# A change to a kernel

A Trainium2 kernel in Tile for eight cores. Each change is traced through the code before it is run; then its result is given, and at the end why.

## The reference

~~~python
import numpy as np
import jax
import jax.numpy as jnp
def _softmax(x, axis=-1):
    return jax.nn.softmax(x, axis=axis)
def _gelu(x):
    return jax.nn.gelu(x, approximate=True)
def _silu(x):
    return jax.nn.silu(x)
def _sigmoid(x):
    return jax.nn.sigmoid(x)
def _layernorm(x, axis=-1, eps=1e-5):
    m = jnp.mean(x, axis=axis, keepdims=True)
    v = jnp.var(x, axis=axis, keepdims=True)
    return (x - m) / jnp.sqrt(v + eps)
def _scatter_add(tgt, idx, src, axis=0):
    return tgt.at[idx].add(src)
def _segment_sum(src, seg, n):
    return jax.ops.segment_sum(src, seg, n)
kernel_name = 'mk_rec_standalone_d1_rec_c916c6'
def setup_float32(seed: int = 0):
    np.random.seed(seed)
    _w = jnp.asarray
    def _rec_inputs():
        import jax
        import jax.numpy as jnp
        _rk = jax.random.key(0)
        r_embedded_features = -0.000611745 + 1.00059 * jax.random.normal(jax.random.fold_in(_rk, 1), (1024, 39, 16), jnp.float32)
        return r_embedded_features
    r_embedded_features = _rec_inputs()
    def _L0_rec_setup():
        import jax, jax.numpy as jnp
        import numpy as np
        B, F0, D = (4096, 39, 16)
        CIN = [128, 128, 128]
        def _cin_layer(X0, Xi, W, b):
            H = W.shape[0]
            F0_, Fi = (X0.shape[1], Xi.shape[1])
            Wr = W.reshape(H, F0_, Fi)
            return jnp.einsum('hjk,bjd,bkd->bhd', Wr, X0, Xi) + b[None, :, None]
        key = jax.random.key(0)
        ks = jax.random.split(key, 4)
        x = jax.random.normal(ks[0], (B, F0, D), dtype=jnp.float32)
        fields = [F0] + CIN
        inp = {'embedded_features': x}
        for i in range(len(CIN)):
            cin = F0 * fields[i]
            cout = fields[i + 1]
            kw = jax.random.fold_in(ks[1], i)
            inp[f'W{i}'] = jax.random.normal(kw, (cout, cin), dtype=jnp.float32) / np.sqrt(cin)
            inp[f'b{i}'] = jnp.zeros((cout,), dtype=jnp.float32)
        return inp
    _L0_rec_all = _L0_rec_setup()
    _L0_rec_in = {k: v for k, v in _L0_rec_all.items() if k in ('W0', 'b0', 'W1', 'b1', 'W2', 'b2', )}
    del _L0_rec_all
    return {
        "r_embedded_features": r_embedded_features,
        "L0_rec_W0": _L0_rec_in["W0"],
        "L0_rec_b0": _L0_rec_in["b0"],
        "L0_rec_W1": _L0_rec_in["W1"],
        "L0_rec_b1": _L0_rec_in["b1"],
        "L0_rec_W2": _L0_rec_in["W2"],
        "L0_rec_b2": _L0_rec_in["b2"],
    }
def reference_float32(r_embedded_features, L0_rec_W0, L0_rec_b0, L0_rec_W1, L0_rec_b1, L0_rec_W2, L0_rec_b2):
    import jax
    import jax.numpy as jnp
    def _L0_rec_ref(embedded_features, W0, b0, W1, b1, W2, b2):
        import jax, jax.numpy as jnp
        import numpy as np
        B, F0, D = (4096, 39, 16)
        CIN = [128, 128, 128]
        def _cin_layer(X0, Xi, W, b):
            H = W.shape[0]
            F0_, Fi = (X0.shape[1], Xi.shape[1])
            Wr = W.reshape(H, F0_, Fi)
            return jnp.einsum('hjk,bjd,bkd->bhd', Wr, X0, Xi) + b[None, :, None]
        X0 = embedded_features
        Ws = [(W0, b0), (W1, b1), (W2, b2)]
        Xi = X0
        res = []
        for W, b in Ws:
            Xi = _cin_layer(X0, Xi, W, b)
            res.append(Xi.sum(axis=2))
        return jnp.concatenate(res, axis=1)
    y = _L0_rec_ref(r_embedded_features, L0_rec_W0, L0_rec_b0, L0_rec_W1, L0_rec_b1, L0_rec_W2, L0_rec_b2)
    return y
_drawn_inputs = setup_float32
def setup_float32(seed=0):
    import zlib
    import numpy as np
    out = dict(_drawn_inputs(seed))
    spreads = {'L0_rec_b0': (0.0, 0.1), 'L0_rec_b1': (0.0, 0.1), 'L0_rec_b2': (0.0, 0.1)}
    factors = {}
    for name, (base, spread) in spreads.items():
        noise = np.random.default_rng([zlib.crc32(name.encode()), seed]).standard_normal(out[name].shape)
        drawn = base * np.exp(spread * noise) if base else spread * noise
        out[name] = jnp.asarray(drawn.astype(out[name].dtype))
    for name, factor in factors.items():
        out[name] = (out[name] * factor).astype(out[name].dtype)
    return out
def setup_inputs():
    return {k: jnp.asarray(v).astype(jnp.bfloat16) for k, v in setup_float32(0).items()}
def reference(**inputs):
    out = reference_float32(**{k: v.astype(jnp.float32) for k, v in inputs.items()})
    return jax.tree.map(lambda v: v.astype(jnp.bfloat16), out)
~~~

## The kernel

This version passes the check below.

~~~python
from contextlib import ExitStack
import concourse.bass as bass
from concourse import mybir
from concourse.masks import make_identity
BF = mybir.dt.bfloat16
F32 = mybir.dt.float32
ACTF = mybir.ActivationFunctionType
MULT = mybir.AluOpType.mult
ADD = mybir.AluOpType.add
ET = mybir.EngineType
AXX = mybir.AxisListType.X
F = 39
D = 16
H = 128
P = 128
NB = [16, 32, 32, 32, 16]
NC = len(NB)
B0 = [sum(NB[:c]) for c in range(NC)]
BL = B0[-1]
PEB = (0, 1, 2, 3, 4)
XR = 59
def input_shard_spec():
    return {"r_embedded_features": (("core_a", "core_b", "hbm"), None, None),
            "L0_rec_W2": (("core_a", "core_b", "hbm"), None)}
def view(ap, dims, off=0, parts=None, p0=0):
    p = ap.ap[0]
    return bass.AP(ap.tensor, ap.offset + p0 * p[0] + off, [[p[0], parts or p[1]]] + [list(x) for x in dims])
def kernel(tc, ins, outs):
    nc = tc.nc
    x0 = ins["r_embedded_features"]
    w0, w1, w2 = (ins["L0_rec_W%d" % i] for i in range(3))
    b0, b1, b2 = (ins["L0_rec_b%d" % i] for i in range(3))
    out = outs[0]
    with (
        tc.tile_pool(name="const", bufs=1) as cst,
        tc.tile_pool(name="zp", bufs=4) as zp,
        tc.tile_pool(name="bp", bufs=2) as bp,
        tc.tile_pool(name="ps", bufs=2, space=bass.MemoryType.PSUM) as ps,
        tc.tile_pool(name="ps1", bufs=1, space=bass.MemoryType.PSUM) as ps1,
        tc.tile_pool(name="dr", bufs=1, space=bass.MemoryType.DRAM) as dr,
        ExitStack() as ms,
    ):
        ms.enter_context(tc.manual_schedule(engines={ET.PE, ET.DVE, ET.Activation, ET.SP}))
        def ctile(shape, dt, name):
            return cst.tile(shape, dt, name=name)
        wb = ctile([P, 58, F], BF, "wb")
        w1n = bp.tile([P, F * H], BF, name="w1n", tag="wn", bufs=1)
        bb = ctile([P, 3], BF, "bb")
        w0v = w0[:, :].rearrange("h (j k) -> h j k", j=F)
        def load_w1(a, b):
            nc.sync.dma_start(out=w1n[:, a * H:b * H], in_=w1[:, a * H:b * H])
        xt0 = ctile([P, 256], BF, "xt0")
        xt = ctile([F, 2048], BF, "xt")
        xs = dr.tile([XR, 2048], BF, name="xs")
        x0v = x0[:, :, :].rearrange("b j d -> j b d")
        def load_x(dst, r0, r1, ba, bb_):
            nc.sync.dma_start(out=dst[r0:r1, ba * D:bb_ * D].rearrange("p (b d) -> p b d", d=D),
                              in_=x0v[r0 % F:r0 % F + r1 - r0, ba:bb_, :])
        nc.vector.memset(xt0[64:P, :], 0.0)
        load_x(xt0, 0, F, 0, NB[0])
        load_x(xt0, F, 64, 0, NB[0])
        nc.sync.dma_start(out=wb[:, 0:F, :], in_=w0v)
        nc.sync.dma_start(out=wb[:, F:58, :], in_=w0v[:, 0:58 - F, :])
        e1_ = B0[2]
        load_x(xs, 0, F, 0, e1_)
        load_x(xs, F, XR, 0, e1_)
        ident = ctile([P, P], BF, "ident")
        make_identity(nc, ident[:])
        load_w1(36, 39)
        load_w1(0, 12)
        for i, b in enumerate((b0, b1, b2)):
            nc.gpsimd.dma_start(out=bb[:, i:i + 1], in_=b[:].unsqueeze(1))
        bxs = []
        for bias in (b1, b2):
            t = ctile([P, H], BF, "bx%d" % len(bxs))
            v = bias[:]
            nc.sync.dma_start(out=t[:], in_=bass.AP(v.tensor, v.offset, [[0, P], [1, H]]))
            bxs.append(t)
        b1x, b2w = bxs
        load_w1(12, 20)
        wz = ctile([P, 512], BF, "wz")
        nc.vector.memset(wz[:], 0.0)
        def warm(k, n=512):
            wp = ps1.tile([P, 512], F32, name="wp", tag="acc1")
            for _ in range(k):
                nc.tensor.matmul(wp[:, 0:n], lhsT=wz[:, 0:P], rhs=wz[:, 0:n], start=True, stop=True)
        warm(5)
        idd = ctile([P, 59], BF, "idd")
        nc.vector.tensor_copy(out=idd[:, 0:F], in_=ident[:, 0:F])
        nc.vector.tensor_copy(out=idd[:, F:59], in_=ident[:, 0:59 - F])
        sel = ctile([P, 8, 3, F], BF, "sel")
        nc.vector.tensor_copy(out=sel[:, 7, :, :], in_=view(ident[:], [[0, 3], [1, F]]))
        nc.vector.tensor_copy(out=sel[:, 0:7, :, :], in_=view(idd[:], [[3, 7], [1, 3], [1, F]]))
        rsel = ctile([P, 4, 4, 32], BF, "rsel")
        mask = ctile([P, 8], F32, "mask")
        mask2 = ctile([P, 2], F32, "mask2")
        xq = ctile([P, 16, 40], BF, "xq")
        e1 = ctile([P, P], BF, "e1")
        e16 = ctile([P, P], BF, "e16")
        bf = ctile([P, 3], F32, "bf")
        b2x = ctile([P, 1], F32, "b2x")
        for r in range(4):
            nc.scalar.copy(out=rsel[:, r, :, :], in_=view(ident[:], [[0, 4], [4, 32]], r))
        nc.gpsimd.memset(xq[:, :, 39:40], 1.0)
        for t, val in ((e1, 1.0), (e16, float(D))):
            nc.gpsimd.memset(t[:], 0.0)
            nc.gpsimd.memset(t[0:1, :], val)
        def small_consts():
            nc.vector.tensor_reduce(out=mask[:], in_=ident[:].rearrange("p (b d) -> p b d", d=D), axis=AXX, op=ADD)
            nc.vector.tensor_reduce(out=mask2[:], in_=mask[:].rearrange("p (q e) -> p e q", e=2), axis=AXX, op=ADD)
            nc.vector.tensor_scalar_mul(out=b2x[:], in0=bf[:, 2:3], scalar1=16.0)
        wa = ctile([P, F, 58], BF, "wa")
        nc.gpsimd.tensor_copy(out=wa[:, :, F:58], in_=wb[:, 0:F, 0:58 - F])
        ws = ctile([P, 7, 3, F], BF, "ws")
        w0t = ctile([117, 7, H], BF, "w0t")
        def w0_add(eng, a, b):
            ns = 3 if b < 7 else 2
            eng.tensor_tensor(out=ws[:, a:b, 0:ns, :], in0=view(wa[:], [[3, b - a], [1, ns], [59, F]], 3 * a),
                                    in1=view(wb[:], [[3 * F, b - a], [F, ns], [F + 1, F]], 3 * F * a), op=ADD)
        def w0_tr():
            tpw = ps1.tile([117, 7, H], BF, name="tpw", tag="res")
            for t in range(7):
                m = 117 if t < 6 else 78
                nc.tensor.transpose(tpw[0:m, t, :], view(ws[:], [[1, m]], t * 117), ident[:])
            nc.scalar.copy(out=w0t[:, 0:3, :], in_=tpw[:, 0:3, :])
            nc.vector.tensor_copy(out=w0t[:, 3:6, :], in_=tpw[:, 3:6, :])
            nc.scalar.copy(out=w0t[0:78, 6, :], in_=tpw[0:78, 6, :])
        ar = ctile([117, 2048], BF, "ar")
        xsv = xs[:, :]
        XW = xsv.ap[0][0]
        def xsrc(dims, off):
            return bass.AP(xsv.tensor, xsv.offset + off, [list(x) for x in dims])
        def load_bt(c):
            n, o = NB[c] * D, B0[c] * D
            bt = bp.tile([117, 7, n], BF, name="bt", tag="bt")
            nc.sync.dma_start(out=ar[:, o:o + n], in_=xsrc([[0, 3], [XW, F], [1, n]], o))
            for s in range(3):
                nt = 7 if s < 2 else 6
                nc.sync.dma_start(out=bt[s * F:(s + 1) * F, 0:nt, :], in_=xsrc([[XW, F], [3 * XW, nt], [1, n]], o + s * XW))
            return bt
        def load_xr_nat(c, xr=None):
            n, o = NB[c] * D, B0[c] * D
            xr = xr or bp.tile([P, 12, n], BF, name="xr", tag="xr")
            nc.sync.dma_start(out=xr[:, 9:12, :], in_=xsrc([[0, 128], [XW, 3], [1, n]], o + 36 * XW))
            return xr
        def load_xg(c, xr, g, eng=None):
            n, o = NB[c] * D, B0[c] * D
            (eng or nc.sync).dma_start(out=xr[:, g, :], in_=xsrc([[XW, 4], [0, 32], [1, n]], o + 4 * g * XW))
        def load_xr(c, xr, ga, gb, eng=None):
            n, o = NB[c] * D, B0[c] * D
            for j in range(4):
                (eng or nc.sync).dma_start(out=xr[32 * j:32 * j + 32, ga:gb, :],
                                           in_=xsrc([[0, 32], [4 * XW, gb - ga], [1, n]], o + (4 * ga + j) * XW))
        w1t = ctile([P, F, H], BF, "w1t")
        w2t = ctile([P, F, H], BF, "w2t")
        w2p = ctile([P, 5, H], BF, "w2p")
        w2m = ctile([P, 624], BF, "w2m")
        def w2_load():
            v = w2[:, :]
            nc.sync.dma_start(out=w2p[0:112, :, :], in_=bass.AP(v.tensor, v.offset, [[640, 7], [F * H, 16], [1, 640]]))
            nc.sync.dma_start(out=w2p[112:128, 0:4, :], in_=w2[:, 35 * H:39 * H])
        def w2_share():
            tpw = ps.tile([P, 624], BF, name="tpw3", tag="t")
            for b in range(5):
                m = 128 if b < 4 else 112
                nc.tensor.transpose(tpw[:, b * 128:b * 128 + m], w2p[0:m, b, :], ident[0:m, 0:m])
            nc.scalar.copy(out=w2m[:], in_=tpw[:])
            return gather(w2m[:], 624, "w2g")
        def w2_place(w2g, b):
            na = 8 if b < 4 else 7
            nc.scalar.copy(out=view(w2t[:], [[5 * H, na], [16, 8], [1, 16]], b * H),
                           in_=view(w2g[:], [[16, na], [624, 8], [1, 16]], b * 128))
        def prep_w(dst, i0, srcs, eng=0):
            for q in range(0, len(srcs), 8):
                n = min(8, len(srcs) - q)
                tpw = ps.tile([P, 8, H], BF, name="tpw2", tag="t")
                for i in range(n):
                    nc.tensor.transpose(tpw[:, i, :], srcs[q + i], ident[:])
                if eng:
                    nc.vector.tensor_copy(out=dst[:, i0 + q:i0 + q + n, :], in_=tpw[:, 0:n, :])
                else:
                    nc.scalar.copy(out=dst[:, i0 + q:i0 + q + n, :], in_=tpw[:, 0:n, :])
        def w1g(g):
            return [view(w1n[:], [[4, 128]], 4 * g * H + r) for r in range(4)]
        x1 = ctile([P, 2048], BF, "x1")
        def l1_mm(acc, z, m, a, b):
            for t in range(a, b):
                nc.tensor.matmul(acc[:], lhsT=w0t[0:m, t, :], rhs=z[0:m, t - a, :], start=(t == 0), stop=(t == 6))
        def rep_x1(c):
            n, o = NB[c] * D, B0[c] * D
            xk = bp.tile([P, 4, n], BF, name="xk", tag="xk")
            for r in range(4):
                rp = ps.tile([P, n], F32, name="rp", tag="g" if r < 2 else "t")
                nc.tensor.matmul(rp[:], lhsT=view(rsel[:], [[1, 128]], r * 128), rhs=x1[:, o:o + n], start=True, stop=True)
                nc.scalar.copy(out=xk[:, r, :], in_=rp[:])
            return xk
        def x1_evac(c, acc):
            n, o = NB[c] * D, B0[c] * D
            nc.scalar.activation(out=x1[:, o:o + n], in_=acc[:], func=ACTF.Identity, bias=bf[:, 0:1])
        nps = []
        xq_evac = []
        def l1_first():
            n = NB[0] * D
            ap_ = ps.tile([117, n], F32, name="selp", tag="g")
            nc.tensor.matmul(ap_[:], lhsT=view(sel[:], [[1, 117]], 7 * 117), rhs=xt0[:], start=True, stop=True)
            nc.scalar.copy(out=ar[:, 0:n], in_=ap_[:])
            nc.scalar.copy(out=wa[:, :, 0:F], in_=wb[:, 0:F, :])
            for g in range(3):
                load_xg(0, xr[0], g)
            load_xr(0, xr[0], 3, 9, nc.gpsimd)
            load_w1(20, 36)
            zs = []
            for q in range(4):
                a, b = 2 * q, min(2 * q + 2, 7)
                m = 117 if b < 7 else 78
                bq = ps.tile([117, 2, n], F32, name="selp", tag=("acc2", "g")[q % 2])
                for t in range(a, b):
                    nc.tensor.matmul(bq[0:m, t - a, :], lhsT=view(sel[:], [[1, m]], t * 117), rhs=xt0[:],
                                     start=True, stop=True)
                z = ctile([117, 2, n], BF, "z0%d" % q)
                nc.vector.tensor_tensor(out=z[0:m, 0:b - a, :], in0=bq[0:m, 0:b - a, :],
                                        in1=view(ar[:], [[0, b - a], [1, n]], 0, parts=m), op=MULT)
                zs.append((z, m, a, b))
            warm(1)
            nc.vector.memset(view(wb[:], [[F + 1, F]]), 0.0)
            w0_add(nc.vector, 0, 6)
            w0_add(nc.gpsimd, 6, 7)
            w0_tr()
            nc.vector.tensor_copy(out=bf[:], in_=bb[:])
            np0 = ps.tile([P, 2, n], F32, name="np0", tag="acc2")
            for i in range(2):
                nc.tensor.matmul(np0[:, i, :], lhsT=view(ident[:], [[0, 128]], 36 + i),
                                 rhs=xt0[:], start=True, stop=True)
            prep_w(w1t, 36, [view(w1n[:], [[1, 128]], j * H) for j in (36, 37, 38)])
            prep_w(w1t, 0, w1g(0), 1)
            acc = ps1.tile([P, n], F32, name="acc1", tag="acc1")
            for z, m, a, b in zs:
                l1_mm(acc, z, m, a, b)
            x1_evac(0, acc)
            np1 = ps.tile([P, n], F32, name="np1", tag="t")
            nc.tensor.matmul(np1[:], lhsT=view(ident[:], [[0, 128]], 38), rhs=xt0[:], start=True, stop=True)
            small_consts()
            zn = zp.tile([P, 3, n], BF, name="zs", tag="zs", bufs=4)
            nc.vector.tensor_tensor(out=zn[:, 0:2, :], in0=np0[:], in1=view(x1[:], [[0, 2], [1, n]], 0), op=MULT)
            nc.vector.tensor_tensor(out=zn[:, 2, :], in0=np1[:], in1=x1[:, 0:n], op=MULT)
            xk = bp.tile([P, 4, n], BF, name="xk", tag="xk")
            for h in range(2):
                rp = ps.tile([P, 2, n], F32, name="rp", tag="g")
                for r in range(2):
                    nc.tensor.matmul(rp[:, r, :], lhsT=view(rsel[:], [[1, 128]], (2 * h + r) * 128), rhs=x1[:, 0:n],
                                     start=True, stop=True)
                nc.scalar.copy(out=xk[:, 2 * h:2 * h + 2, :], in_=rp[:])
            nps.append(zn)
            return xk
        def layer1(c, bt, mid=None):
            n, o = NB[c] * D, B0[c] * D
            acc = ps1.tile([P, n], F32, name="acc1", tag="acc1")
            for a, b in ((0, 2), (2, 4), (4, 6), (6, 7)) if c == 1 else ((0, 3), (3, 6), (6, 7)):
                m = 117 if b < 7 else 78
                z = zp.tile([P, b - a, n], BF, name="zl", **(dict(tag="z") if c == 1 or b < 7 else dict(tag="zs", bufs=4)))
                nc.vector.tensor_tensor(out=z[0:m, :, :], in0=bt[0:m, a:b, :],
                                        in1=view(ar[:], [[0, b - a], [1, n]], o, parts=m), op=MULT)
                l1_mm(acc, z, m, a, b)
            if mid:
                mid()
            x1_evac(c, acc)
            if c == 1:
                return None
            xd = dr.tile([P, n], BF, name="xd%d" % c)
            nc.sync.dma_start(out=xd[:, :], in_=x1[:, o:o + n])
            xk = bp.tile([P, 4, n], BF, name="xk", tag="xk")
            xdv = xd[:, :]
            nc.sync.dma_start(out=xk[:], in_=bass.AP(xdv.tensor, xdv.offset, [[0, 4], [4 * n, 32], [1, 4 * n]]))
            return xk
        x2t = ctile([P, 16, P], BF, "x2t")
        G = ctile([P, 40, P], BF, "G")
        G4 = ctile([P, 40, NB[-1]], BF, "G4")
        nc.gpsimd.memset(G[:, :, BL:P], 0.0)
        def l2_acc(c):
            n, ng = NB[c] * D, NB[c] // 8
            if c == NC - 1:
                accs = [ps.tile([P, H], F32, name="acc2", tag="acc2")[:], ps1.tile([P, H], F32, name="acc2b", tag="acc1")[:]]
                for a in accs:
                    nc.tensor.matmul(a, lhsT=e1[:], rhs=b1x[:], start=True, stop=False)
                return accs
            acc = ps.tile([P, n], F32, name="acc2", tag="acc2")
            if c in PEB:
                nc.tensor.matmul(acc[:], lhsT=e1[:], rhs=view(b1x[:], [[0, ng], [1, H]]), start=True, stop=False)
            return [acc[:, i * H:(i + 1) * H] for i in range(ng)] + [acc[:]]
        def l2_mm(c, acc, k, z, stop, groups=None):
            ng = NB[c] // 8
            for i in groups or range(ng):
                nc.tensor.matmul(acc[i], lhsT=z[:, i * H:(i + 1) * H], rhs=w1t[:, k, :],
                                 start=False,
                                 stop=stop and (i == ng - 1 or c == NC - 1))
        def nat_z(c, xr, eng):
            n, o = NB[c] * D, B0[c] * D
            if eng is nc.vector:
                z = zp.tile([P, 3, n], BF, name="zs", tag="zs", bufs=4)
                eng.tensor_tensor(out=z[:], in0=xr[:, 9:12, :], in1=view(x1[:], [[0, 3], [1, n]], o), op=MULT)
            else:
                z = zp.tile([P, 3, n], BF, name="nz", tag="nz", bufs=1)
                for i in range(3):
                    eng.tensor_tensor(out=z[:, i, :], in0=xr[:, 9 + i, :], in1=x1[:, o:o + n], op=MULT)
            return z
        def l2_nat(c, acc, z):
            for i in range(3):
                l2_mm(c, acc, 36 + i, z[:, i, :], False)
        def l2_unit(c, acc, xr, xk, r, ga, gb, last=False):
            n = NB[c] * D
            z = zp.tile([P, gb - ga, n], BF, name="z", tag="z")
            nc.vector.tensor_tensor(out=z[:], in0=xr[:, ga:gb, :], in1=view(xk[:], [[0, gb - ga], [1, n]], r * n), op=MULT)
            if last and c == NC - 1:
                for i in range(NB[c] // 8):
                    for g in range(ga, gb):
                        l2_mm(c, acc, 4 * g + r, z[:, g - ga, :], g == gb - 1, [i])
            else:
                for g in range(ga, gb):
                    l2_mm(c, acc, 4 * g + r, z[:, g - ga, :], last and g == gb - 1)
        def l2_gz(c, xr, xk, g):
            n = NB[c] * D
            z = zp.tile([P, 4, n], BF, name="zs", tag="zs", bufs=4)
            nc.vector.tensor_tensor(out=z[:], in0=xk[:], in1=view(xr[:], [[0, 4], [1, n]], g * n), op=MULT)
            return z
        def l2_g(c, acc, xr, xk, g, last=False, z=None):
            if z is None:
                z = l2_gz(c, xr, xk, g)
            for r in range(4):
                l2_mm(c, acc, 4 * g + r, z[:, r, :], last and r == 3)
        def l2_end(c, acc):
            t0 = B0[c] // 8
            if c not in PEB:
                nc.vector.tensor_tensor(out=x2t[:, t0:t0 + NB[c] // 8, :], in0=acc[-1],
                                        in1=view(b1x[:], [[0, NB[c] // 8], [1, H]]), op=ADD)
            elif c < NC - 1:
                nc.scalar.copy(out=x2t[:, t0:t0 + NB[c] // 8, :], in_=acc[-1])
            else:
                for i in range(NB[c] // 8):
                    nc.scalar.copy(out=x2t[:, t0 + i, :], in_=acc[i])
        bd = ctile([P, 16, 2, 40], BF, "bd")
        def prep_bd_x():
            tpx = ps1.tile([P, 16, 40], BF, name="tpx", tag="res")
            for t in range(16):
                nc.tensor.transpose(tpx[:, t, 0:F], xt[0:F, t * 128:(t + 1) * 128], ident[0:F, 0:F])
            return lambda: nc.scalar.copy(out=xq[:, :, 0:F], in_=tpx[:, :, 0:F])
        def prep_bd(a, b_):
            for b in range(a, b_):
                nc.scalar.activation(out=bd[:, :, b, :], in_=xq[:], func=ACTF.Copy, scale=mask2[:, b:b + 1])
        def gram_g(c):
            nt, t0 = NB[c] // 8, B0[c] // 8
            gps = [ps.tile([P, nt, 2, 40], F32, name="gp", tag=("g", "t")[i % 2]) for i in range(4)]
            for t in range(nt):
                for i in range(4):
                    nc.tensor.matmul(gps[i][:, t, :, :], lhsT=x2t[32 * i:32 * i + 32, t0 + t, :],
                                     rhs=bd[32 * i:32 * i + 32, t0 + t, :, :], start=True, stop=True)
            for i in range(4):
                dst = view(G[:], [[8, nt], [1, 2], [P, 40]], B0[c] + 2 * i)
                if c == NC - 1:
                    dst = view(G4[:], [[8, nt], [1, 2], [NB[c], 40]], 2 * i)
                if c == NC - 1 and i % 2 == 1 or c == NC - 2 and i == 3:
                    pend.append((dst, gps[i]))
                else:
                    nc.scalar.copy(out=dst, in_=gps[i][:])
        pend = []
        def flush():
            for dst, gp in pend:
                nc.vector.tensor_copy(out=dst, in_=gp[:])
            pend.clear()
        r0s = ctile([P, P], BF, "r0s")
        r0t = ctile([P, 32, D - 2], F32, "r0t")
        def r0_sum(a, b):
            v = x1[:, a * D:b * D].rearrange("p (b d) -> p b d", d=D)
            w = D // 2
            while w:
                t = r0s[:, a:b].unsqueeze(2) if w == 1 else r0t[:, 0:b - a, D - 2 * w:D - w]
                nc.gpsimd.tensor_tensor(out=t, in0=v[:, :, 0:w], in1=v[:, :, w:2 * w], op=ADD)
                v, w = t, w // 2
        def gather(src, w, name):
            every = ctile([src.shape[0], 8, w], BF, name)
            with tc.collective(replica_groups=[list(range(8))], shared_outs=[every[:]], sems=1) as cc:
                (recv,) = cc.sems
                inc = cc.remote_dma_broadcast_einops(every[:], src, remote_sem=recv, repeat="R p f -> S p R f")
                cc.wait_inc(recv, inc, acquire=[every[:]])
            return every
        outv = out[:, :].rearrange("(r b) h -> b r h", r=8)
        xr = {0: bp.tile([P, 12, NB[0] * D], BF, name="xr", tag="xr")}
        xk = {0: l1_first()}
        bt = load_bt(1)
        xr[1] = bp.tile([P, 12, NB[1] * D], BF, name="xr", tag="xr")
        load_x(xs, 0, F, e1_, P)
        load_x(xs, F, XR, e1_, P)
        load_xr(1, xr[1], 0, 6)
        load_xr(1, xr[1], 6, 9)
        load_xr_nat(1, xr[1])
        acc = l2_acc(0)
        for i in range(3):
            l2_mm(0, acc, 36 + i, nps[0][:, i, :], False)
        prep_w(w1t, 4, w1g(1) + w1g(2))
        prep_w(w1t, 12, w1g(3) + w1g(4))
        l2_g(0, acc, xr[0], xk[0], 0)
        l2_g(0, acc, xr[0], xk[0], 1)
        l2_g(0, acc, xr[0], xk[0], 2)
        l2_g(0, acc, xr[0], xk[0], 3)
        prep_w(w1t, 20, w1g(5) + w1g(6))
        l2_g(0, acc, xr[0], xk[0], 4)
        prep_w(w1t, 28, w1g(7) + w1g(8))
        z5 = l2_gz(0, xr[0], xk[0], 5)
        layer1(1, bt)
        bt = load_bt(2)
        nc.sync.dma_start(out=xt[:], in_=xs[0:F, :])
        w2_load()
        l2_g(0, acc, xr[0], xk[0], 5, z=z5)
        l2_g(0, acc, xr[0], xk[0], 6)
        xk[1] = rep_x1(1)
        l2_g(0, acc, xr[0], xk[0], 7)
        l2_g(0, acc, xr[0], xk[0], 8, True)
        l2_end(0, acc)
        prev = acc
        for c in range(1, NC):
            acc = l2_acc(c)
            def unit(u):
                if c <= 2 or c == 3 and u == 0:
                    l2_unit(c, acc, xr[c], xk[c], u, 0, 5)
                    l2_unit(c, acc, xr[c], xk[c], u, 5, 9, u == 3)
                else:
                    l2_unit(c, acc, xr[c], xk[c], u, 0, 9, u == 3)
            if c == NC - 1:
                r0_sum(B0[c - 1], B0[c])
                r0_sum(BL, P)
                rb = ctile([P, 2, H], BF, "rb")
            else:
                r0_sum(B0[c - 1], B0[c])
            if c > 1:
                l2_nat(c, acc, nz)
            if c + 1 < NC:
                xr[c + 1] = load_xr_nat(c + 1)
                load_xr(c + 1, xr[c + 1], 0, 9)
                if c + 2 < NC:
                    bt_next = load_bt(c + 2)
            if c == 1:
                for ga in (0, 3, 6):
                    l2_unit(c, acc, xr[c], xk[c], 0, ga, ga + 3)
                l2_nat(c, acc, nat_z(c, xr[c], nc.vector))
                l2_unit(c, acc, xr[c], xk[c], 1, 0, 3)
            if c + 1 < NC:
                xk[c + 1] = layer1(c + 1, bt)
                if c + 2 < NC:
                    bt = bt_next
            if c + 1 < NC:
                nz = nat_z(c + 1, xr[c + 1], nc.gpsimd)
            if c > 1:
                unit(0)
                l2_end(c - 1, prev)
            if c == 1:
                l2_unit(c, acc, xr[c], xk[c], 1, 3, 9)
                prep_bd_x()()
                prep_bd(0, 2)
            if c > 1:
                gram_g(c - 1)
                unit(1)
            flush()
            if c == 2:
                pass
            if c == 3:
                pass
            if c == NC - 1:
                r0p = ps.tile([P, H], BF, name="r0p", tag="g")
                nc.tensor.transpose(r0p[:], r0s[:], ident[:])
                r0 = ctile([P, H], BF, "r0")
                nc.scalar.copy(out=r0[:], in_=r0p[:])
                ea = gather(r0[:], H, "ea")
                nc.sync.dma_start(out=outv[:, :, 0:H], in_=ea[:])
                r2p = ps1.tile([P, 2, H], F32, name="r2p", tag="res")
                nc.tensor.matmul(r2p[:, 0, :], lhsT=G[:, 39, :], rhs=ident[:], start=True, stop=True)
                nc.tensor.matmul(r2p[:, 1, :], lhsT=e16[:], rhs=b2w[:], start=True, stop=False)
                def r2_mm(a, b):
                    for j in range(a, b):
                        nc.tensor.matmul(r2p[:, 1, :], lhsT=G[:, j, :], rhs=w2t[:, j, :], start=False, stop=(j == F - 1))
                r2_mm(0, F)
                nc.scalar.copy(out=rb[0:BL], in_=r2p[0:BL])
                eb = gather(rb[0:BL].rearrange("p l h -> p (l h)"), 2 * H, "eb")
                nc.sync.dma_start(out=outv[0:BL, :, H:3 * H], in_=eb[0:BL, :, :])
            unit(2)
            if c == 1:
                gram_g(0)
            if c == NC - 2:
                for b in range(5):
                    w2_place(w2g, b)
            if c < NC - 1:
                unit(3)
                if c == 2:
                    w2g = w2_share()
            else:
                l2_unit(c, acc, xr[c], xk[c], 3, 0, 9, True)
                l2_end(c, acc)
            prev = acc
        c = NC - 1
        gram_g(c)
        flush()
        nb = NB[c]
        rp = ps.tile([P, nb], F32, name="rl", tag="acc2")
        for j in range(F):
            nc.tensor.matmul(rp[:], lhsT=w2t[:, j, :], rhs=G4[:, j, :], start=(j == 0), stop=(j == F - 1))
        rc = ctile([P, nb], BF, "rc")
        nc.scalar.activation(out=rc[:], in_=rp[:], func=ACTF.Identity, bias=b2x[:])
        fp = ps.tile([nb, 2, H], BF, name="fp", tag="t")
        nc.tensor.transpose(fp[:, 0, :], G4[:, 39, :], ident[:])
        nc.tensor.transpose(fp[:, 1, :], rc[:], ident[:])
        rl = ctile([nb, 2, H], BF, "rl2")
        nc.scalar.copy(out=rl[:], in_=fp[:])
        ec = gather(rl[:].rearrange("p l h -> p (l h)"), 2 * H, "ec")
        nc.sync.dma_start(out=outv[BL:P, :, H:3 * H], in_=ec[:])
~~~

## The check

Each version is built for the chip and then run in the instruction-level simulator with its race detector on. The run must end, and the outputs must be finite and agree with the reference within bounds. A version can fail by a data race, a semaphore race, a deadlock, NaN or inf, wrong values, a read of memory that it has not written, or a refusal by the build. The simulator fills memory that was never written with NaN and refuses most reads of bytes that still belong to an earlier tile. Tile gives a tile its slot at its first write; tiles of one tag take their slots in the order in which the code first writes them, while other ready work may be reordered; a deadlock over slots is found when the kernel is built.

## Change 1, to the kernel above

~~~diff
--- before.py
+++ after.py
@@ -69,7 +69,7 @@
         load_w1(36, 39)
         load_w1(0, 12)
         for i, b in enumerate((b0, b1, b2)):
-            nc.gpsimd.dma_start(out=bb[:, i:i + 1], in_=b[:].unsqueeze(1))
+            nc.sync.dma_start(out=bb[:, i:i + 1], in_=b[:].unsqueeze(1))
         bxs = []
         for bias in (b1, b2):
             t = ctile([P, H], BF, "bx%d" % len(bxs))
@@ -84,7 +84,7 @@
             wp = ps1.tile([P, 512], F32, name="wp", tag="acc1")
             for _ in range(k):
                 nc.tensor.matmul(wp[:, 0:n], lhsT=wz[:, 0:P], rhs=wz[:, 0:n], start=True, stop=True)
-        warm(5)
+        warm(6)
         idd = ctile([P, 59], BF, "idd")
         nc.vector.tensor_copy(out=idd[:, 0:F], in_=ident[:, 0:F])
         nc.vector.tensor_copy(out=idd[:, F:59], in_=ident[:, 0:59 - F])
@@ -207,7 +207,6 @@
             nc.scalar.copy(out=wa[:, :, 0:F], in_=wb[:, 0:F, :])
             for g in range(3):
                 load_xg(0, xr[0], g)
-            load_xr(0, xr[0], 3, 9, nc.gpsimd)
             load_w1(20, 36)
             zs = []
             for q in range(4):
@@ -217,14 +216,17 @@
                 for t in range(a, b):
                     nc.tensor.matmul(bq[0:m, t - a, :], lhsT=view(sel[:], [[1, m]], t * 117), rhs=xt0[:],
                                      start=True, stop=True)
+                if q == 3:
+                    w0_add(nc.vector, 0, 4)
                 z = ctile([117, 2, n], BF, "z0%d" % q)
                 nc.vector.tensor_tensor(out=z[0:m, 0:b - a, :], in0=bq[0:m, 0:b - a, :],
                                         in1=view(ar[:], [[0, b - a], [1, n]], 0, parts=m), op=MULT)
                 zs.append((z, m, a, b))
-            warm(1)
-            nc.vector.memset(view(wb[:], [[F + 1, F]]), 0.0)
-            w0_add(nc.vector, 0, 6)
+            warm(2)
+            nc.gpsimd.memset(view(wb[:], [[F + 1, F]]), 0.0)
+            w0_add(nc.gpsimd, 4, 6)
             w0_add(nc.gpsimd, 6, 7)
+            load_xr(0, xr[0], 3, 9, nc.gpsimd)
             w0_tr()
             nc.vector.tensor_copy(out=bf[:], in_=bb[:])
             np0 = ps.tile([P, 2, n], F32, name="np0", tag="acc2")
~~~

### Trace

1. Hunks, in order.
 - Hunk 1: the three loads into `bb[:, i:i + 1]` move from the gpsimd queue to the sync queue.
 - Hunk 2: `warm(5)` becomes `warm(6)`, on PSUM tag `acc1`.
 - Hunk 3: `load_xr(0, xr[0], 3, 9, nc.gpsimd)` leaves its place before `load_w1(20, 36)`.
 - Hunk 4: `w0_add(nc.vector, 0, 4)` is put in the `q == 3` trip; `warm(1)` becomes `warm(2)`; the memset of `wb` at step `F + 1` moves to gpsimd; tiles 4..5 of `ws` are added on gpsimd; `load_xr` comes back after the adds.

2. `bb` on sync. Each load moves a [128, 1] bf16 column with no cast, transpose or accumulate, which the Trainium skill's DMA page allows on HWDGE. The only reader is `nc.vector.tensor_copy(out=bf[:], in_=bb[:])`, later in the code, and Tile's tracked dependency makes it wait. The loads precede everything in `l1_first` on SP and wait on no computed data, so no cycle arises. Closed.

3. `warm(6)` and `warm(2)`. Each call takes one `wp` tile from `ps1` tag `acc1`, bufs 1, and writes it with `start=True`. The first is released after its last matmul, the second after its own, and `acc1` of layer 1 comes afterwards. All writers are PE and the tile has no reader. Only the matmul count grows. Closed.

4. `load_xr` moved. It writes `xr[0][:, 3:9, :]`, read first by `l2_g(0, ...)` at g = 3, well after `l1_first` returns. Its source `xs` was stored earlier by `load_x(xs, 0, F, 0, e1_)` and its companion. Does the tile get its slot otherwise? `load_xg(0, xr[0], g)` writes it first, on sync, as before. The move can only delay data. Closed.

5. `w0_add(nc.vector, 0, 4)`: operands. With b = 4, `ns` = 3; output `ws[:, 0:4, 0:3, :]`. `in0` is `wa` at 3t + s + 59j; a row of `wa` has 58 elements, so this is wa[j, j + m] with m = 3t + s in 0..11. Its writers are the gpsimd copy of columns 39..57 and the scalar copy of columns 0..38, both earlier in code order. `in1` is `wb` at 39m + 40j, which is wb[j + m, j]; rows up to 49 are loaded by the two sync DMAs. Every byte is written first. All operands are SBUF tiles starting at partition 0, so the quadrant hazard does not arise.

6. What does that `in1` hold for m = 0? Trip t = 0, s = 0: `in0` is wa[j, j] = W[j, j], and `in1` is wb[j, j], element 40j. The moved memset `view(wb[:], [[F + 1, F]])` has step 40 and count 39: exactly wb[j, j], j = 0..38. Its purpose is to make the m = 0 sum W[j, j] + 0. For m = 1..19 the sum is W[j, j+m] + W[j+m, j], one weight per unordered pair, with the wrap in the extended rows.

7. In the new order the vector add of tiles 0..3 stands in code before the memset. Tile tracks write-after-read, so the gpsimd memset of `wb` waits for the vector add's read; no race, but the add sees the unzeroed diagonal. Hence ws[:, 0, 0, j] = 2 W[j, j]. Does anything rewrite it? The later adds cover tiles 4..5 and 6 only. `w0_tr` transposes `ws` tile 0 into `w0t[:, 0, :]` as it is.

8. Use of the doubled row: selector `sel` tile 0, s = 0 is the identity, and `ar` holds x_j, so z is x_j squared. `l1_mm` multiplies it by 2 W[j, j]. The same `w0t` serves `layer1` for chunks 1..4, so all of `x1` is off by the sum of W[j, j] x_j². W has spread about 1/39, so that extra has variance near 39·3/1521 = 0.077, about 0.28 of spread, against `x1` values of order 1. Summed over d, the mean part is 16·ΣW[j, j], order 2.5, while an output entry has spread of a few units. Far beyond bf16 rounding.

9. Remaining gpsimd adds. `w0_add(nc.gpsimd, 4, 6)` has shape [128, 2, 3, 39], all SBUF bf16, no PSUM. Its m is 12..17, so it never touches the diagonal. The memset and adds act on the same partitions, and dependencies are tracked. Cycle? Vector waits on `wa`; gpsimd's memset waits on vector's add; PE's `w0_tr` waits on gpsimd; nothing gpsimd needs lies behind `w0_tr`. Closed.

10. Weighing: no race, deadlock or unwritten read is shown. The doubled diagonal holds on every schedule and stays finite. The forecast is finite outputs that disagree with the reference, in all three layers.

Verdict before the run: it gives wrong values (chance of passing: 3 in 100).

### Result

The version gave wrong values.

~~~text
AssertionError: relative error 4.067976e-01 > 2e-2
assert 0.406797574765932 < 0.02
~~~

## Trying a fix

Steps 6 to 8 found this fault: the message's relative error 4.067976e-01 against 2e-2 fits their doubled diagonal. The repair has to zero the diagonal of `wb` before the first `w0_add`, yet after the copies into `wa`, and can keep gpsimd and the split.

~~~diff
--- before.py
+++ after.py
@@ -218,4 +218,5 @@
                                      start=True, stop=True)
                 if q == 3:
+                    nc.gpsimd.memset(view(wb[:], [[F + 1, F]]), 0.0)
                     w0_add(nc.vector, 0, 4)
                 z = ctile([117, 2, n], BF, "z0%d" % q)
@@ -224,5 +225,4 @@
                 zs.append((z, m, a, b))
             warm(2)
-            nc.gpsimd.memset(view(wb[:], [[F + 1, F]]), 0.0)
             w0_add(nc.gpsimd, 4, 6)
             w0_add(nc.gpsimd, 6, 7)
~~~

The vector add now follows the memset in code and waits for it, so tile 0 of `ws` holds W[j, j] once. Both copies into `wa` still precede the memset and keep the diagonal. The new wait of vector on gpsimd leads back only to those copies and the weight loads, so no cycle appears. No tile or slot is added. A fault hidden by the wrong values remains possible but unlikely. Chance of passing: 93 in 100.

The patched version passed the check.

The run confirms that the memset ahead of the add is enough; the patched version was not run on a chip. It cures the fault and keeps the split over the engines, but vector's add, which already waited for gpsimd's copy into `wa`, must now wait for gpsimd's memset as well. The memset could also stand straight after the scalar copy into `wa`. "leads back only to those copies and the weight loads" is false: `nc.scalar.copy(out=ar[:, 0:n], in_=ap_[:])` stands ahead on scalar and waits for a matmul. That matmul reads `sel` and `xt0` and needs nothing from the memset or the add, so there is still no cycle.

## Why change 1 failed

Tile's tracked dependencies follow code order: they order two accesses but do not choose which comes first. An in-place edit of an operand must therefore stand in code ahead of the add that needs it. Before the change the memset directly preceded `w0_add(nc.vector, 0, 6)`. A chip would compute the same doubled weights (not run): the order is fixed by dependencies and the arithmetic is wrong.

The trace in hindsight. The forecast was right, by the true cause. Step 6 asked what `in1` holds at m = 0, and step 7 decided it by setting the vector add before the memset in code order. Recounted: memset step 40, count 39; tiles 0..3 cover m = 0..11, with rows of `wb` up to 11 + 38 = 49; tiles 4..5 cover m = 12..17; 39·3/1521 = 0.077, root about 0.28; 16·√39/39 is about 2.6. Step 7's orderly write-after-read agrees with a result of wrong values and no race report. The trace named no second fault, and the patched version's pass shows none.

To carry over. When part of an add is hoisted above other work, check whether an in-place edit of its operand, such as zeroing a diagonal, stood between the old place and the new one: tracked dependencies preserve whichever code order is written, right or wrong.
